# Query projection prologue: first token block normalised in halves, first four query tiles reordered by operand part, high half of x taken from PSUM by ScalarE

A Trainium2 kernel in raw Bass, reviewed for correctness before it was run.

## The reference

~~~python
import numpy as np
import jax
import jax.numpy as jnp
def _softmax(x, axis=-1):
    return jax.nn.softmax(x, axis=axis)
def _gelu(x):
    return jax.nn.gelu(x, approximate=True)
def _silu(x):
    return jax.nn.silu(x)
def _sigmoid(x):
    return jax.nn.sigmoid(x)
def _layernorm(x, axis=-1, eps=1e-05):
    m = jnp.mean(x, axis=axis, keepdims=True)
    v = jnp.var(x, axis=axis, keepdims=True)
    return (x - m) / jnp.sqrt(v + eps)
def _scatter_add(tgt, idx, src, axis=0):
    return tgt.at[idx].add(src)
def _segment_sum(src, seg, n):
    return jax.ops.segment_sum(src, seg, n)
kernel_name = 'mk_perceiver_d1_seqx_r2_850773'
def setup_inputs(seed: int=0):
    np.random.seed(seed)
    _w = jnp.asarray
    def _rec_inputs():
        import jax
        import jax.numpy as jnp
        _rk = jax.random.key(seed)
        x = -0.0002928 + 1 * jax.random.normal(jax.random.fold_in(_rk, 1), (64, 32, 512), jnp.float32)
        _lenS = 32 - jax.random.randint(jax.random.fold_in(_rk, 7), (64,), 0, max(1, 32 // 4) + 1, jnp.int32)
        _lenS2 = 257 - jax.random.randint(jax.random.fold_in(_rk, 8), (64,), 0, max(1, 257 // 4) + 1, jnp.int32)
        _ctx_1024P = jax.random.normal(jax.random.fold_in(_rk, 11), (64, 16, 512), jnp.float32)
        _ctx_1024c = jax.random.dirichlet(jax.random.fold_in(_rk, 511), 0.3 * jnp.ones((16,), jnp.float32), (64, 257))
        _ctx_1024t = jnp.einsum('bsk,bkd->bsd', _ctx_1024c, _ctx_1024P)
        _ctx_1024t = _ctx_1024t * jax.lax.rsqrt(jnp.mean(jnp.square(_ctx_1024t)) + 1e-12) * 0.953939
        ctx_1024 = 4.13588e-05 + 0.999923 * (_ctx_1024t + 0.3 * jax.random.normal(jax.random.fold_in(_rk, 611), (64, 257, 512), jnp.float32))
        return (x, ctx_1024)
    x, ctx_1024 = _rec_inputs()
    def _L0_xattn_setup():
        import jax, jax.numpy as jnp
        import numpy as np
        DIM = 512
        NUM_HEADS = 16
        DIM_HEAD = 64
        INNER = NUM_HEADS * DIM_HEAD
        SCALE = DIM_HEAD ** (-0.5)
        def _layernorm(x, gamma, beta, eps=1e-05):
            mu = jnp.mean(x, axis=-1, keepdims=True)
            var = jnp.mean(jnp.square(x - mu), axis=-1, keepdims=True)
            return (x - mu) * jax.lax.rsqrt(var + eps) * gamma + beta
        key = jax.random.key(seed)
        ks = jax.random.split(key, 8)
        B, SQ, SK = (2, 1024, 2048)
        x = jax.random.normal(ks[0], (B, SQ, DIM), dtype=jnp.float32)
        context = jax.random.normal(ks[1], (B, SK, DIM), dtype=jnp.float32)
        ln_gamma = jnp.ones((DIM,), jnp.float32)
        ln_beta = jnp.zeros((DIM,), jnp.float32)
        w_q = jax.random.normal(ks[2], (DIM, INNER), dtype=jnp.float32) / np.sqrt(DIM)
        w_kv = jax.random.normal(ks[3], (DIM, 2 * INNER), dtype=jnp.float32) / np.sqrt(DIM)
        w_out = jax.random.normal(ks[4], (INNER, DIM), dtype=jnp.float32) / np.sqrt(INNER)
        b_out = jnp.zeros((DIM,), jnp.float32)
        gate = jnp.array([0.5], jnp.float32)
        return {'x': x, 'context': context, 'ln_gamma': ln_gamma, 'ln_beta': ln_beta, 'w_q': w_q, 'w_kv': w_kv, 'w_out': w_out, 'b_out': b_out, 'gate': gate}
    _L0_xattn_all = _L0_xattn_setup()
    _L0_xattn_in = {k: v for k, v in _L0_xattn_all.items() if k in ('ln_gamma', 'ln_beta', 'w_q', 'w_kv', 'w_out', 'b_out', 'gate')}
    del _L0_xattn_all
    def _L0_attn_setup():
        import jax, jax.numpy as jnp
        import numpy as np
        DIMS = 512
        HEADS = 16
        HEAD_DIM = DIMS // HEADS
        key = jax.random.key(seed)
        k_x, k_q, k_k, k_v = jax.random.split(key, 4)
        scale = 1.0 / np.sqrt(DIMS)
        return {'input_seq_embs': jax.random.normal(k_x, (4, 2048, DIMS), dtype=jnp.float32), 'W_Q': jax.random.normal(k_q, (DIMS, DIMS), dtype=jnp.float32) * scale, 'W_K': jax.random.normal(k_k, (DIMS, DIMS), dtype=jnp.float32) * scale, 'W_V': jax.random.normal(k_v, (DIMS, DIMS), dtype=jnp.float32) * scale}
    _L0_attn_all = _L0_attn_setup()
    _L0_attn_in = {k: v for k, v in _L0_attn_all.items() if k in ('W_Q', 'W_K', 'W_V')}
    del _L0_attn_all
    def _L0_ffn_setup():
        import jax, jax.numpy as jnp
        import numpy as np
        DIM = 512
        HIDDEN = 1536
        SCALE = 1.0 / 127.0
        def _dequant(w_int, dtype):
            return w_int.astype(dtype) * jnp.asarray(SCALE, dtype)
        key = jax.random.key(seed)
        k_x, k_g, k_u, k_d = jax.random.split(key, 4)
        x = jax.random.normal(k_x, (4, 1024, DIM), dtype=jnp.float32)
        w_gate = jax.random.randint(k_g, (HIDDEN, DIM), -127, 128, dtype=jnp.int32)
        w_up = jax.random.randint(k_u, (HIDDEN, DIM), -127, 128, dtype=jnp.int32)
        w_down = jax.random.randint(k_d, (DIM, HIDDEN), -127, 128, dtype=jnp.int32)
        return {'x': x, 'w_gate': w_gate, 'w_up': w_up, 'w_down': w_down}
    _L0_ffn_all = _L0_ffn_setup()
    _L0_ffn_in = {k: v for k, v in _L0_ffn_all.items() if k in ('w_gate', 'w_up', 'w_down')}
    del _L0_ffn_all
    return {'x': x, 'ctx_1024': ctx_1024, 'L0_xattn_ln_gamma': _L0_xattn_in['ln_gamma'], 'L0_xattn_ln_beta': _L0_xattn_in['ln_beta'], 'L0_xattn_w_q': _L0_xattn_in['w_q'], 'L0_xattn_w_kv': _L0_xattn_in['w_kv'], 'L0_xattn_w_out': _L0_xattn_in['w_out'], 'L0_xattn_b_out': _L0_xattn_in['b_out'], 'L0_xattn_gate': _L0_xattn_in['gate'], 'L0_attn_W_Q': _L0_attn_in['W_Q'], 'L0_attn_W_K': _L0_attn_in['W_K'], 'L0_attn_W_V': _L0_attn_in['W_V'], 'L0_ffn_w_gate': _L0_ffn_in['w_gate'], 'L0_ffn_w_up': _L0_ffn_in['w_up'], 'L0_ffn_w_down': _L0_ffn_in['w_down']}
def reference(x, ctx_1024, L0_xattn_ln_gamma, L0_xattn_ln_beta, L0_xattn_w_q, L0_xattn_w_kv, L0_xattn_w_out, L0_xattn_b_out, L0_xattn_gate, L0_attn_W_Q, L0_attn_W_K, L0_attn_W_V, L0_ffn_w_gate, L0_ffn_w_up, L0_ffn_w_down):
    import jax
    import jax.numpy as jnp
    def _L0_xattn_ref(x, context, ln_gamma, ln_beta, w_q, w_kv, w_out, b_out, gate):
        import jax, jax.numpy as jnp
        import numpy as np
        DIM = 512
        NUM_HEADS = 16
        DIM_HEAD = 64
        INNER = NUM_HEADS * DIM_HEAD
        SCALE = DIM_HEAD ** (-0.5)
        def _layernorm(x, gamma, beta, eps=1e-05):
            mu = jnp.mean(x, axis=-1, keepdims=True)
            var = jnp.mean(jnp.square(x - mu), axis=-1, keepdims=True)
            return (x - mu) * jax.lax.rsqrt(var + eps) * gamma + beta
        B, SQ, _ = x.shape
        SK = context.shape[1]
        xn = _layernorm(x, ln_gamma, ln_beta)
        q = (xn @ w_q).reshape(B, SQ, NUM_HEADS, DIM_HEAD)
        kv = context @ w_kv
        k, v = jnp.split(kv, 2, axis=-1)
        k = k.reshape(B, SK, NUM_HEADS, DIM_HEAD)
        v = v.reshape(B, SK, NUM_HEADS, DIM_HEAD)
        scores = jnp.einsum('bqhd,bkhd->bhqk', q * SCALE, k)
        attn = jax.nn.softmax(scores, axis=-1)
        out = jnp.einsum('bhqk,bkhd->bqhd', attn, v).reshape(B, SQ, INNER)
        out = out @ w_out + b_out
        return out * jnp.tanh(gate[0])
    def _L0_attn_ref(input_seq_embs, W_Q, W_K, W_V):
        import jax, jax.numpy as jnp
        import numpy as np
        DIMS = 512
        HEADS = 16
        HEAD_DIM = DIMS // HEADS
        B, L, d = input_seq_embs.shape
        H, hd = (HEADS, HEAD_DIM)
        Q = (input_seq_embs @ W_Q.T).reshape(B, L, H, hd)
        K = (input_seq_embs @ W_K.T).reshape(B, L, H, hd)
        V = (input_seq_embs @ W_V.T).reshape(B, L, H, hd)
        sK = jax.nn.softmax(jnp.swapaxes(K, -1, -2), axis=-1)
        tran_V = jnp.einsum('bldh,blhe->blde', sK, V)
        out = jnp.einsum('blhd,blde->blhe', jax.nn.softmax(Q, axis=-1), tran_V)
        return out.reshape(B, L, d)
    def _L0_ffn_ref(x, w_gate, w_up, w_down):
        import jax, jax.numpy as jnp
        import numpy as np
        DIM = 512
        HIDDEN = 1536
        SCALE = 1.0 / 127.0
        def _dequant(w_int, dtype):
            return w_int.astype(dtype) * jnp.asarray(SCALE, dtype)
        wg = _dequant(w_gate, x.dtype)
        wu = _dequant(w_up, x.dtype)
        wd = _dequant(w_down, x.dtype)
        gate = jnp.einsum('bsd,hd->bsh', x, wg)
        up = jnp.einsum('bsd,hd->bsh', x, wu)
        h = jax.nn.silu(gate) * up
        return jnp.einsum('bsh,dh->bsd', h, wd)
    x = x + _L0_xattn_ref(_layernorm(x, axis=-1), ctx_1024, L0_xattn_ln_gamma, L0_xattn_ln_beta, L0_xattn_w_q, L0_xattn_w_kv, L0_xattn_w_out, L0_xattn_b_out, L0_xattn_gate)
    x = x + _L0_attn_ref(_layernorm(x, axis=-1), L0_attn_W_Q, L0_attn_W_K, L0_attn_W_V)
    x = x + _L0_ffn_ref(_layernorm(x, axis=-1), L0_ffn_w_gate, L0_ffn_w_up, L0_ffn_w_down)
    return x
_drawn_inputs = setup_inputs
def setup_inputs(seed=0):
    import zlib
    import numpy as np
    out = dict(_drawn_inputs(seed))
    spreads = {'L0_xattn_ln_gamma': (1.0, 0.55),
     'L0_xattn_ln_beta': (0.0, 0.578),
     'L0_xattn_b_out': (0.0, 0.1)}
    factors = {}
    for name, (base, spread) in spreads.items():
        noise = np.random.default_rng([zlib.crc32(name.encode()), seed]).standard_normal(out[name].shape)
        drawn = base * np.exp(spread * noise) if base else spread * noise
        out[name] = jnp.asarray(drawn.astype(out[name].dtype))
    for name, factor in factors.items():
        out[name] = (out[name] * factor).astype(out[name].dtype)
    return out
~~~

## The kernel before

This version passed the check below.

Parts that the change does not touch are left out, as marked.

~~~python
from contextlib import ExitStack
from dataclasses import dataclass
import concourse.bass as bass
from concourse import mybir
ALU = mybir.AluOpType
ACT = mybir.ActivationFunctionType
F32 = mybir.dt.float32
F32R = mybir.dt.float32r
AX_X = mybir.AxisListType.X
P = 128
EPS = 1e-5
class Count:
    def __init__(self, sem, per, credit=0):
        self.sem, self.per, self.credit = sem, per, credit
    def at(self, turn, n):
        first = turn if isinstance(turn, int) else turn.min_val
        assert first * self.per + self.credit + n > 0
        return turn * self.per + (self.credit + n)
class Chain:
    def __init__(self, eng, sem, turn, per, before=0):
        self.eng, self.sem, self.turn, self.per, self.n = eng, sem, turn, per, before
    def step(self, ins):
        self.n += 1
        ins.then_inc(self.sem, 1)
        self.eng.wait_ge(self.sem, self.turn * self.per + self.n)
class Scope:
    def __init__(self, nc, ctx, name):
        self.nc, self.ctx, self.name = nc, ctx, name
    def sb(self, name, shape, dt=F32):
        return self.ctx.enter_context(self.nc.sbuf_tensor(f"{self.name}_{name}", shape, dt, align_bytes=64))
    def pair(self, name, shape):
        return self.sb(name + "_hi", shape, F32R), self.sb(name + "_lo", shape, F32R)
    def psum(self):
        return self.ctx.enter_context(self.nc.psum_tensor(f"{self.name}_ps", [P, 8, 512], F32))
    def sem(self, name):
        return self.ctx.enter_context(self.nc.semaphore(f"{self.name}_{name}"))
# ... lines 37 to 44 left out
class WeightSplit:
    RING = 6
    def __init__(self, s, pieces, width, dt=F32, scale=1.0):
        self.pieces, self.scale = pieces, scale
        self.raw = [s.sb(f"raw{i}", [P, width], dt) for i in range(self.RING)]
        self.loaded = [s.sem(f"w_loaded{i}") for i in range(self.RING)]
        self.hi_done, self.lo_done = s.sem("w_hi_done"), s.sem("w_lo_done")
    def load(self, eng, numbers):
        for n in numbers:
            if n >= self.RING:
                eng.wait_ge(self.lo_done, n - self.RING + 1)
            eng.dma_start(self.raw[n % self.RING][:, :], self.pieces[n][0]).then_inc(self.loaded[n % self.RING], 16)
    def round(self, act, numbers):
        for n in numbers:
            act.wait_ge(self.loaded[n % self.RING], 16 * (n // self.RING + 1))
            act.activation(self.pieces[n][1], self.raw[n % self.RING][:, :], ACT.Copy, scale=self.scale)\
                .then_inc(self.hi_done, 1)
    def split(self, dve, numbers):
        for n in numbers:
            dve.wait_ge(self.loaded[n % self.RING], 16 * (n // self.RING + 1))
            dve.wait_ge(self.hi_done, n + 1)
            dve.scalar_tensor_tensor(self.pieces[n][2], self.raw[n % self.RING][:, :], self.scale,
                                     f32(self.pieces[n][1]), ALU.mult, ALU.subtract).then_inc(self.lo_done, 1)
def norm_moments(dve, chain, src, stats, moments, shifted, tiles, asked, loaded=None):
    for i in range(tiles):
        if loaded:
            dve.wait_ge(loaded[i], 16)
        ins = dve.bn_stats(stats[:, i, :], src[:, i, :])
    chain.step(ins)
    dve.memset(shifted[:, 0:tiles], EPS)
    for i in range(tiles):
        ins = dve.bn_aggr(moments[:, i, :], stats[:, i, :])
    chain.step(ins)
    dve.tensor_tensor(shifted[:, 0:tiles], shifted[:, 0:tiles], moments[:, 0:tiles, 1], ALU.add)\
        .then_inc(asked.sem, 1)
def norm_scale(dve, dst, src, moments, rstd, tiles):
    for i in range(tiles):
        ins = dve.tensor_scalar(dst[:, i, :], src[:, i, :], moments[:, i, 0:1], rstd[:, i:i + 1],
                                ALU.subtract, ALU.mult)
    return ins
def project_queries(nc, ahead, q_stored, x, gamma, beta, wq, q_dram, identity, scale):
    tokens, dim = x.shape
    inner = wq.shape[1]
    DC, PAIRS, TT = dim // P, inner // P, 4
    N = TT * P
    TURNS = tokens // N
    with ExitStack() as ctx:
        s = Scope(nc, ctx, "q")
        w = s.pair("wq", [P, DC * inner])
        wsrc = wq.rearrange("(c p) n -> c p n", p=P)
        pieces = []
        for h in range(inner // dim):
            for c in range(DC):
                a = c * inner + h * dim
                pieces.append((wsrc[c, :, h * dim:(h + 1) * dim], w[0][:, a:a + dim], w[1][:, a:a + dim]))
        weights = WeightSplit(s, pieces, dim)
        wt = [t[:, :].rearrange("p (c n) -> p c n", c=DC) for t in w]
        xin, xn, xn2 = s.sb("xin", [P, TT, dim]), s.sb("xn", [P, TT, dim]), s.sb("xn2", [P, TT, dim])
        stats, moments = s.sb("stats", [P, TT, 6]), s.sb("moments", [P, TT, 2])
        shifted, rstd, power = s.sb("shifted", [P, TT]), s.sb("rstd", [P, TT]), s.sb("power", [P, TT])
        ident = s.sb("ident", [P, P])
        g, b = s.sb("gamma", [P, DC]), s.sb("beta", [P, DC])
        affine = s.sb("affine", [P, DC, N])
        xT = [s.pair(f"xT{i}", [P, DC, N]) for i in range(2)]
        q = s.sb("q", [P, PAIRS, N])
        ps = s.psum()
        x_first = [s.sem(f"x_first{i}") for i in range(TT)]
        once, x_loaded = s.sem("once"), s.count("x_loaded", 16)
        normed, early = s.count("normed", 1), s.sem("early")
        DVE_STEPS, SCALED = 5, 3
        dve_chain = s.sem("dve_chain")
        var_ready, rstd_done, power_set = s.count("var_ready", 2), s.count("rstd_done", 2), s.sem("power_set")
        turned, affine_done = s.count("turned", DC), s.count("affine_done", DC, 0)
        xhi_done, xlo_done = s.count("xhi_done", DC), s.count("xlo_done", DC)
        q_ready, q_done = s.count("q_ready", PAIRS), s.count("q_done", PAIRS)
        block = ctx.enter_context(nc.Block())
        @block.sync
        def _(sp):
            def load(tokens_of):
                sp.dma_start(xin[:, :, :], x[tokens_of, :].rearrange("(i p) d -> p i d", p=P))\
                    .then_inc(x_loaded.sem, 16)
            for i in range(TT):
                sp.dma_start(xin[:, i, :], x[i * P:(i + 1) * P, :]).then_inc(x_first[i], 16)
            sp.sem_inc(x_loaded.sem, 16)
            sp.dma_start(ident[:, :], identity).then_inc(once, 16)
            sp.dma_start(g[:, :], gamma).then_inc(once, 16)
            sp.dma_start(b[:, :], beta).then_inc(once, 16)
            weights.load(sp, range(len(pieces)))
            sp.wait_ge(normed.sem, normed.at(0, 1))
            load(bass.ds(N, N))
            sp.dma_start(ahead.wk[:, :, :], ahead.wk_src).then_inc(early, 16)
            sp.dma_start(ahead.w_v[:, :, :], ahead.wv_src).then_inc(early, 16)
            sp.dma_start(ahead.raw_T[:, :, :], ahead.T_src).then_inc(early, 16)
            sp.dma_start(ahead.raw_n[:, :, :], ahead.n_src).then_inc(early, 16)
            for t in range(1, TURNS - 1):
                sp.wait_ge(normed.sem, normed.at(t, 1))
                load(slice(t * N + N, t * N + 2 * N))
            for done in q_stored:
                sp.wait_ge(done.sem, done.at(0, 16))
            sp.dma_start(ahead.q[:, :, :], q_dram[:, :, 0:P]).then_inc(early, 16)
            sp.wait_ge(early, 80)
        @block.gpsimd
        def _(pool):
            pool.memset(power[:, :], -0.5).then_inc(power_set, 1)
            pool.wait_ge(power_set, 1)
            for t in range(TURNS):
                for k in range(2):
                    pool.wait_ge(var_ready.sem, var_ready.at(t, k + 1))
                    pool.tensor_tensor(rstd[:, :], shifted[:, :], power[:, :], ALU.pow).then_inc(rstd_done.sem, 1)
                    if t == 0:
                        if k == 0:
                            pool.wait_ge(dve_chain, SCALED)
                        else:
                            pool.wait_ge(normed.sem, normed.at(0, 1))
                        for n in range(2) if k == 0 else range(2, len(pieces)):
                            pool.wait_ge(weights.hi_done, n + 1)
                            pool.tensor_tensor(pieces[n][2], weights.raw[n % weights.RING][:, :], f32(pieces[n][1]),
                                               ALU.subtract).then_inc(weights.lo_done, 1)
        @block.vector
        def _(dve):
            def normalise(t, chain):
                if t > 0:
                    dve.wait_ge(x_loaded.sem, x_loaded.at(t, 16))
                norm_moments(dve, chain, xin, stats, moments, shifted, TT, var_ready,
                             x_first if t == 0 else None)
                dve.wait_ge(rstd_done.sem, rstd_done.at(t, 1))
                chain.step(norm_scale(dve, xn, xin, moments, rstd, TT))
                norm_moments(dve, chain, xn, stats, moments, shifted, TT, var_ready)
                dve.wait_ge(rstd_done.sem, rstd_done.at(t, 2))
                norm_scale(dve, xn2, xn, moments, rstd, TT).then_inc(normed.sem, 1)
            def split_x(t):
                if t == 0:
                    dve.wait_ge(once, 48)
                for c in range(DC):
                    dve.wait_ge(turned.sem, turned.at(t, c + 1))
                    dve.tensor_scalar(affine[:, c, :], ps[:, c, :], g[:, c:c + 1], b[:, c:c + 1],
                                      ALU.mult, ALU.add).then_inc(affine_done.sem, 1)
                for c in range(DC):
                    dve.wait_ge(xhi_done.sem, xhi_done.at(t, c + 1))
                    dve.tensor_tensor(xT[t % 2][1][:, c, :], affine[:, c, :], f32(xT[t % 2][0][:, c, :]), ALU.subtract)\
                        .then_inc(xlo_done.sem, 1)
            for t in range(TURNS):
                normalise(t, Chain(dve, dve_chain, t, DVE_STEPS))
                split_x(t)
        @block.scalar
        def _(act):
            for done in q_stored:
                act.sem_inc(done.sem, 16)
            weights.round(act, range(len(pieces)))
            def high_x(t):
                for c in range(DC):
                    act.wait_ge(affine_done.sem, affine_done.at(t, c + 1))
                    act.activation(xT[t % 2][0][:, c, :], affine[:, c, :], ACT.Copy).then_inc(xhi_done.sem, 1)
            high_x(0)
            for t in range(TURNS):
                def store(m):
                    act.wait_ge(q_done.sem, q_done.at(t, 2 * m + 2))
                    act.dma_start(q_dram[:, 2 * m:2 * m + 2, t * N:t * N + N], q[:, 2 * m:2 * m + 2, :])\
                        .then_inc(q_stored[m].sem, 16)
                for j in range(PAIRS):
                    act.wait_ge(q_ready.sem, q_ready.at(t, j + 1))
                    if j % 2 == 0:
                        act.wait_ge(q_stored[j // 2].sem, q_stored[j // 2].at(t, 0))
                    act.activation(q[:, j, :], ps[:, 4 + j % 4, :], ACT.Copy, scale=scale).then_inc(q_done.sem, 1)
                    if j % 2 == 0 and j > 0:
                        store(j // 2 - 1)
                    if j == 5 and t + 1 < TURNS:
                        high_x(t + 1)
                store(PAIRS // 2 - 1)
        @block.tensor
        def _(pe):
            def turn_x(t):
                pe.wait_ge(normed.sem, normed.at(t, 1))
                for c in range(DC):
                    if t > 0:
                        pe.wait_ge(affine_done.sem, affine_done.at(t - 1, c + 1))
                    for i in range(TT):
                        mm = pe.transpose(ps[:, c, i * P:(i + 1) * P], xn2[:, i, c * P:(c + 1) * P], ident[:, :])
                    mm.then_inc(turned.sem, 1)
            pe.wait_ge(once, 48)
            turn_x(0)
            for t in range(TURNS):
                for j in range(PAIRS):
                    if t > 0 or j >= 4:
                        pe.wait_ge(q_done.sem, q_done.at(t, j - 3))
                    if j == 5 and t + 1 < TURNS:
                        turn_x(t + 1)
                    for c in range(DC):
                        if t == 0 and j % 4 == 0:
                            pe.wait_ge(weights.lo_done, j + c + 1)
                        if j == 0:
                            pe.wait_ge(xlo_done.sem, xlo_done.at(t, c + 1))
                        mm = three(pe, ps[:, 4 + j % 4, :], [a[:, c, j * P:(j + 1) * P] for a in wt],
                                   [a[:, c, :] for a in xT[t % 2]], c == 0, c == DC - 1)
                    mm.then_inc(q_ready.sem, 1)
def cross_attention(nc, ctx, ps, ident, hw, ahead, q_stored, ctx_nat, ctx_T, last_T, q_dram, v_dram, o_hi, o_lo, identity, heads):
    B, SK, dim = ctx_nat.shape
    inner = v_dram.shape[1]
    DC, PAIRS = dim // P, inner // P
    tokens = q_dram.shape[2]
    SQ = tokens // B
    GB = P // SQ
    TURNS = B // GB
    Q_TURNS = tokens // (4 * P)
    KT = SK // P
    SKE = SK + 1
    HT = P // SQ
    TILES = heads // HT
    BLOCKS = KT * P // SQ
    HE = inner // heads
    assert SK == KT * P + 1 and TILES == 4 and DC == 4 and KT == 2 and 2 * HE == P
    s = Scope(nc, ctx, "x")
    wk, w_v, q, raw_n, raw_T = ahead.wk, ahead.w_v, ahead.q, ahead.raw_n, ahead.raw_T
    fold = hw.fold
    mix = s.sb("mix", [P, DC, GB, heads * SQ])
    cn = [s.pair(f"cn{i}", [P, KT, dim]) for i in range(2)]
    cT = hw.cT
    prob = s.sb("prob", [P, TILES, SKE])
    pT = [s.pair(f"pT{i}", [P, KT, heads * SQ]) for i in range(2)]
    last_p = s.sb("last_p", [P, TILES, GB, SQ])
    last_v = s.sb("last_v", [P, inner])
    last_z, last_t = s.sb("last_z", [P, TILES, SQ]), s.sb("last_t", [P, TILES, SQ])
    own = s.sb("own", [P, GB])
    o = s.pair("o", [P, PAIRS // 2, P])
    blocks = s.sb("blocks", [P, BLOCKS, TILES, SQ])
    prob_T = s.sb("prob_T", [P, KT, heads * SQ])
    negmax, total, share = s.sb("negmax", [P, TILES]), s.sb("total", [P, TILES]), s.sb("share", [P, TILES])
    S_BANK, M_BANK = (0, 1, 2, 5), (6, 7)
    O_BANK = (6, 7)
    A, B2, C = (0, 1), (2, 5), (3, 4)
    FOLD_BANK = (A, B2, C, A, B2, C, C, B2)
    FOLD_AFTER = {3: 2, 4: 4, 5: 6, 6: 12, 7: 10}
    FIRST_FOLD_BANK = (A, B2, C, M_BANK, A, B2, C, M_BANK)
    FIRST_FOLD_AFTER = {4: 2, 5: 4, 6: 6, 7: 8}
# ... lines 279 to 301 left out
    RING, PIECES = len(slots), len(hw.pieces)
    w_loaded = [s.sem(f"w_loaded{i}") for i in range(RING)]
    w_hi_done, w_lo_done = s.sem("w_hi_done"), [s.sem("w_lo_pool"), s.sem("w_lo_dve")]
    def w_low(eng, numbers):
        for n in numbers:
            eng.wait_ge(w_hi_done, n + 1)
# ... lines 308 to 318 left out
    def sync(sp, first_loads):
# ... lines 320 to 324 left out
        def exchange(t, b):
            sp.wait_ge(turned.sem, turned.at(t, (b + 1) * TILES))
            for g in range(HT):
                sp.dma_start(prob_T[:, :, g * P:(g + 1) * P],
# ... lines 329 to 332 left out
        def load_v(t):
            sp.wait_ge(o_ready.sem, o_ready.at(t, 0))
            for g in range(HT):
                dst = last_v[g * SQ:g * SQ + GB, :].rearrange("b (i g e) -> b i g e", g=HT, e=HE)[:, :, g, :]
                src = v_dram[bass.ds(t * GB, GB), :].rearrange("b (i g e) -> b i g e", g=HT, e=HE)[:, :, g, :]
                sp.dma_start(dst, src).then_inc(v_loaded.sem, 16)
        def store_out(t, m):
            sp.wait_ge(o_lo_done.sem, o_lo_done.at(t, m + 1))
            for dst, src in zip((o_hi, o_lo), o):
                sp.dma_start(dst[4 * m:4 * m + 4, :, bass.ds(t * P, P)].rearrange("j p n -> p j n"), f32(src[:, :, :]))\
                    .then_inc(o_stored.sem, 16)
        def load_w(numbers):
            for n in numbers:
                if n == 0:
# ... lines 347 to 392 left out
        for done in (q_loaded, T_loaded, n_loaded):
            sp.sem_inc(done.sem, 16)
        sp.dma_start(ident[:, :], identity).then_inc(ident_loaded, 16)
        sp.dma_start(lT, last_T.rearrange("(c p) b -> p c b", p=P)).then_inc(l_loaded, 16)
        for g in range(HT):
# ... lines 398 to 407 left out
        for done in q_stored:
            sp.wait_ge(done.sem, done.at(Q_TURNS, 0))
        sp.wait_ge(v_stored, 16)
        with sp.Fori(0, TURNS - 1) as t:
            turn(t, True)
        turn(TURNS - 1, False)
    def gpsimd(pool, first_bias):
        def low_T(t, b):
            pool.wait_ge(Thi_done.sem, Thi_done.at(t, b + 1))
            pool.tensor_tensor(cT[b % 2][1][:, :, 0:SK], raw_T[:, :, :], f32(cT[b % 2][0][:, :, 0:SK]),
                               ALU.subtract).then_inc(Tlo_done.sem, 1)
        def low_n(t, b):
            pool.wait_ge(nhi_done.sem, nhi_done.at(t, b + 1))
            pool.tensor_tensor(cn[b % 2][1][:, :, :], raw_n[:, :, :], f32(cn[b % 2][0][:, :, :]),
                               ALU.subtract).then_inc(nlo_done.sem, 1)
        def normalise(t, b):
            for i in range(TILES):
# ... lines 425 to 461 left out
    def tensor(pe):
# ... lines 463 to 487 left out
        def first_scores(t, ahead, i):
            pe.wait_ge(fold_lo.sem, fold_lo.at(t, 2 * PAIRS * ahead + ((8, 8, 16, 16) if ahead else (10, 10, 12, 16))[i]))
            if i == 0:
                pe.wait_ge(Tlo_done.sem, Tlo_done.at(t, GB * ahead + 1))
# ... lines 492 to 567 left out
    def vector(dve, first_bias):
# ... lines 569 to 572 left out
        def invert(t, b, i):
            dve.wait_ge(exp_done.sem, exp_done.at(t, b * TILES + i + 1))
            dve.reciprocal(share[:, i:i + 1], total[:, i:i + 1]).then_inc(share_done.sem, 1)
        def turn_tiles(t, b, tiles):
            for i in tiles:
                dve.wait_ge(probs_ready.sem, probs_ready.at(t, b * TILES + i + 1))
                dve.transpose(blocks[:, :, i, :], prob[:, i, 0:KT * P].rearrange("p (k n) -> p k n", n=SQ))\
                    .then_inc(turned.sem, 1)
        def first_softmax(t, b):
            for i in range(TILES):
# ... lines 583 to 597 left out
        def low_fold(t, ahead, j):
            for h in range(2):
# ... lines 600 to 602 left out
                dve.tensor_tensor(lo, ps[:, fold_order(ahead, j)[0][h], :].rearrange("p (c n) -> p c n", n=SQ), f32(hi),
                                  ALU.subtract).then_inc(fold_lo.sem, 1)
        def keep_last(t):
            dve.wait_ge(last_ready.sem, last_ready.at(t, GB))
# ... lines 607 to 609 left out
            dve.tensor_tensor(last_p[:, :, :, :],
                              last_t[:, :, :].rearrange("p i (b q) -> p i b q", b=1).to_broadcast([P, TILES, GB, SQ]),
                              own[:, :].rearrange("p (i b q) -> p i b q", i=1, q=1).to_broadcast([P, TILES, GB, SQ]),
                              ALU.mult).then_inc(last_kept.sem, 1)
        def low_out(t, m):
            dve.wait_ge(o_hi_done.sem, o_hi_done.at(t, m + 1))
            dve.tensor_tensor(o[1][:, :, :], ps[:, O_BANK[m], :].rearrange("p (j n) -> p j n", n=P),
                              f32(o[0][:, :, :]), ALU.subtract).then_inc(o_lo_done.sem, 1)
        def turn(t, more):
            row_max(t, 1, 0)
# ... lines 620 to 700 left out
    def scalar(act, first_tanh):
        def high_T(t, b):
            act.wait_ge(T_loaded.sem, T_loaded.at(t, 16 * (b + 1)))
            if b >= 2:
                act.wait_ge(scores_ready.sem, scores_ready.at(t, (b - 1) * TILES))
            act.activation(cT[b % 2][0][:, :, 0:SK], raw_T[:, :, :], ACT.Copy).then_inc(Thi_done.sem, 1)
        def high_n(t, b):
            act.wait_ge(n_loaded.sem, n_loaded.at(t, 16 * (b + 1)))
            if b >= 2:
                act.wait_ge(mixed.sem, mixed.at(t, (b - 1) * DC))
            act.activation(cn[b % 2][0][:, :, :], raw_n[:, :, :], ACT.Copy).then_inc(nhi_done.sem, 1)
        def exps(t, b, tiles):
            for i in tiles:
                act.wait_ge(max_done.sem, max_done.at(t, b * TILES + i + 1))
                if b > 0:
                    act.wait_ge(turned.sem, turned.at(t, (b - 1) * TILES + i + 1))
                    if i == 0:
                        act.wait_ge(last_ready.sem, last_ready.at(t, b))
                act.activation(prob[:, i, 0:SK], ps[:, S_BANK[i], 0:SK], ACT.Exp,
                               bias=negmax[:, i:i + 1], accum_out=total[:, i:i + 1]).then_inc(exp_done.sem, 1)
        def high_probs(t, b):
            if b >= 2:
                act.wait_ge(mixed.sem, mixed.at(t, (b - 1) * DC))
            act.wait_ge(moved.sem, moved.at(t, 16 * HT * (b + 1)))
            for k in range(KT):
                act.activation(pT[b % 2][0][:, k, :], prob_T[:, k, :], ACT.Copy).then_inc(pT_hi.sem, 1)
        def high_fold(t, ahead, j):
            act.wait_ge(fold_ready.sem, fold_ready.at(t, PAIRS * ahead + j + 1))
            for h in range(2):
                act.activation(of_head(fold[0], 2 * j + h),
                               ps[:, fold_order(ahead, j)[0][h], :].rearrange("p (c n) -> p c n", n=SQ), ACT.Copy)\
                    .then_inc(fold_hi.sem, 1)
        def w_high(numbers):
            for n in numbers:
                act.wait_ge(w_loaded[n % RING], 16 * (n // RING + 1))
                if n == 0:
                    act.wait_ge(scores_ready.sem, scores_ready.at(TURNS - 1, GB * TILES))
                act.activation(hw.pieces[n][1], slots[n % RING], ACT.Copy).then_inc(w_hi_done, 1)
        def high_out(t, m):
            act.wait_ge(o_ready.sem, o_ready.at(t, m + 1))
# ... lines 741 to 787 left out
        for done in q_stored:
            act.wait_ge(done.sem, done.at(Q_TURNS, 0))
        high_n(0, 0)
        high_T(0, 2)
        act.wait_ge(v_ready, 2)
        act.activation(all_last, ps[0:B, M_BANK[0]:M_BANK[0] + 2, :], ACT.Copy).then_inc(v_copied, 1)
        act.wait_ge(v_copied, 1)
        act.dma_start(v_dram.rearrange("b (h n) -> b h n", h=2), all_last).then_inc(v_stored, 16)
# ... lines 796 to 803 left out
class Ahead:
    def __init__(self, nc, ctx, ctx_nat, ctx_T, wkT, wv, turn):
# ... lines 806 to 808 left out
        DC, PAIRS, KT = dim // P, inner // P, SK // P
# ... lines 810 to 852 left out
def heads_and_mlp(nc, ctx, ps, ident, start, cross, ahead, hw, x, bias, gate, o_hi, o_lo, x2, identity, same_token, wg, wu, wd, out, scale):
    tokens, dim = x.shape
    PAIRS, DC, TT = o_hi.shape[0], dim // P, 4
    TURNS = tokens // (TT * P)
    H, HD = 16, dim // 16
    R, G, GT = P // HD, 4, 8
    hidden = wg.shape[1]
    HC, N, LAST = hidden // P, TT * P, TURNS * TT - 1
# ... lines 861 to 892 left out
    CHUNKS, PER = hidden // dim, dim // P
# ... lines 894 to 923 left out
    FIRST, RING, SOON = gate_up_at[0], len(raw), 3
    LATER = {k: range(a, b) for k, (a, b) in enumerate(((8, 10), (10, 16), (16, 22), (22, 28), (28, 34), (34, 36)))}
    assert FIRST == 8 and len(pieces) == 36
    Y, Q, XT, K, OUT, V, VT, DOTS = 0, 0, 1, 2, 2, 3, 3, 4
    once, power_set, tanh_done, bias_done = s.sem("once"), s.sem("power_set"), s.sem("tanh_done"), s.sem("bias_done")
    in_loaded = [s.count(f"in_loaded{i}", 48 * TT // 2) for i in range(2)]
    NORM_STEPS, SOFTMAX_STEPS = 2, 5
    DVE_STEPS = (NORM_STEPS + SOFTMAX_STEPS) * TT
    DVE_BEFORE = 3 * NORM_STEPS + 2 * SOFTMAX_STEPS - 3
# ... lines 933 to 960 left out
    M_XT, GATE, UP = 4, 4, 5
# ... lines 962 to 965 left out
    def all_steps(eng, step):
# ... lines 967 to 971 left out
        for n in range((TURNS - 2) * TT + 2, LAST + 1):
            step((n - 2) // TT, n - (n - 2) // TT * TT)
    def first_loads(sp, part):
        c, last = cross, cross.last
        if part == 0:
            sp.wait_ge(c.mixed.sem, c.mixed.at(last, 3 * c.mixed.per // c.batches))
            sp.wait_ge(c.turned.sem, c.turned.at(last, c.turned.per))
            sp.wait_ge(c.last_ready.sem, c.last_ready.at(last, c.batches))
        sp.wait_ge(c.o_stored.sem, c.o_stored.at(part + 1, 0))
        load(sp, 0, part)
        if part == 1:
            sp.wait_ge(c.mixed.sem, c.mixed.at(last, c.mixed.per))
            for dst, src in ((mask[:, :], same_token), (gated_bias[:, :], bias.partition_broadcast(P)),
                             (gate_b[:, :], gate.partition_broadcast(P))):
                sp.dma_start(dst, src).then_inc(once, 16)
    def load(sp, t, i):
        n = t * (TT * P) + i * P
        for dst, src in zip(oT[i % 2], (o_hi, o_lo)):
            sp.dma_start(f32(dst[:, :, :]), src[:, :, bass.ds(n, P)].rearrange("j p n -> p j n"))\
                .then_inc(in_loaded[i % 2].sem, 16)
        sp.dma_start(xin[i % 2][:, :], x[bass.ds(n, P), :]).then_inc(in_loaded[i % 2].sem, 16)
    def sync(sp):
        def step(t, i):
            if tile_of(t, i) == 10:
                for done in x2_stored:
                    sp.wait_ge(done.sem, done.at(1, 0))
                load_rows(m_xn, 0, m_x_loaded)
            if there(t, i + 2) and i >= 0:
# ... lines 1000 to 1010 left out
            if tile_of(t, i) == 10:
                load_w(range(FIRST, FIRST + RING))
        def load_w(numbers):
            for n in numbers:
                if n == 0:
                    for done in cross.w_lo_done:
                        sp.wait_ge(done, len(hw.pieces) // 2)
                if RING <= n < FIRST + RING:
                    sp.wait_ge(first_lo, n - RING + 1)
                elif n >= FIRST + RING:
                    sp.wait_ge(w_lo, n - RING - FIRST + 1)
                if n == gate_up_at[1] + 4:
                    sp.wait_ge(x2_stored[0].sem, x2_stored[0].at(TURNS, 0))
                sp.dma_start(raw[n % RING][:, :], pieces[n][0]).then_inc(w_loaded[n % RING], 16)
        def load_rows(dst, of_turn, done):
            sp.dma_start(dst[:, :, :], x2[bass.ds(of_turn * N, N), :].rearrange("(i p) d -> p i d", p=P))\
                .then_inc(done.sem, 16)
        def turn(t, more):
            sp.wait_ge(stored.sem, stored.at(t, 0))
            load_rows(y, t, y_loaded)
            if tile_of(t, 0) == 0:
                load_w(range(FIRST + RING, len(pieces)))
                for done in x2_stored:
                    sp.wait_ge(done.sem, done.at(TURNS, 0))
            if more:
                sp.wait_ge(m_turned.sem, m_turned.at(t, DC))
# ... lines 1037 to 1048 left out
    def add_bias(pool, t, i):
        pool.wait_ge(in_loaded[i % 2].sem, in_loaded[i % 2].at(t, 48 * (i // 2 + 1)))
        pool.tensor_tensor(xin[i % 2][:, :], xin[i % 2][:, :], gated_bias[:, :], ALU.add).then_inc(biased.sem, 1)
    def first_rows(pool):
        pool.wait_ge(bias_done, 1)
        add_bias(pool, 0, 0)
        add_bias(pool, 0, 1)
    def gpsimd(pool):
        def step(t, i):
            if there(t, i + 1):
                pool.wait_ge(var_ready.sem, var_ready.at(t, i + 2))
                pool.tensor_tensor(rstd[:, :], shifted[:, :], power[:, 0:1], ALU.pow).then_inc(rstd_done.sem, 1)
            if there(t, i + 2) and i >= 0:
                add_bias(pool, t, i + 2)
# ... lines 1063 to 1069 left out
            if tile_of(t, i) == 12:
                spread(0)
        def first_low(numbers):
            for n in numbers:
                pool.wait_ge(first_hi, n + 1)
                pool.tensor_tensor(pieces[n][2], raw[n % RING][:, :].bitcast(F32), f32(pieces[n][1]), ALU.subtract)\
                    .then_inc(first_lo, 1)
        def spread(t):
            pool.wait_ge(m_var_ready.sem, m_var_ready.at(t, 1))
            pool.tensor_tensor(m_rstd[:, :], m_shifted[:, :], power[:, :], ALU.pow).then_inc(m_rstd_done.sem, 1)
        pool.sem_inc(x2_done.sem, 4)
        for done in x2_stored:
            pool.sem_inc(done.sem, 16)
        pool.memset(power[:, :], -0.5).then_inc(power_set, 1)
        pool.wait_ge(power_set, 1)
        all_steps(pool, step)
# ... lines 1086 to 1088 left out
    def tensor(pe):
        def project(t, i, k, bank, done):
            for c in range(DC):
                mm = three(pe, ps[:, bank, :], [a[:, c * P:(c + 1) * P] for a in xT],
                           [a[c] for a in w3[k]], c == 0, c == DC - 1)
            mm.then_inc(done.sem, 1)
        def step(t, i):
            if tile_of(t, i) == 0:
                add_out(t, 1, DOTS)
            if there(t, i):
                pe.wait_ge(normed.sem, normed.at(t, i + 1))
                for c in range(DC):
                    mm = pe.transpose(ps[:, XT, c * P:(c + 1) * P], xn[:, 0, c * P:(c + 1) * P], ident[:, :])
# ... lines 1102 to 1106 left out
            if there(t, i):
                pe.wait_ge(xlo_done.sem, xlo_done.at(t, i + 1))
                pe.wait_ge(o_done.sem, o_done.at(t, i - 1))
                if tile_of(t, i) == 0:
# ... lines 1111 to 1135 left out
        def weights_done(pieces):
            for done in cross.w_lo_done:
                pe.wait_ge(done, pieces // 2)
        def add_out(t, i, bank):
            pe.wait_ge(in_loaded[i % 2].sem, in_loaded[i % 2].at(t, 48 * (i // 2 + 1)))
# ... lines 1141 to 1175 left out
        def first(t):
            return isinstance(t, int) and t == 0
        def gate_up(t, k, half):
            if first(t) and half == 0 and k == 0:
                pe.wait_ge(first_lo, FIRST)
# ... lines 1181 to 1186 left out
            for c in range(DC):
                if k == 0 and half == 0:
                    pe.wait_ge(m_xlo.sem, m_xlo.at(t, c + 1))
                mm = three(pe, ps[:, bank + 2 * (k % 2), :], [a[:, c, col] for a in w[n]],
                           [a[:, c, :] for a in m_xT], c == 0, c == DC - 1)
            mm.then_inc(done.sem, 1)
        def down(t, k):
            pe.wait_ge(hlo_done.sem, hlo_done.at(t, k + 1))
# ... lines 1195 to 1237 left out
    def first_tanh(act):
        act.wait_ge(once, 48)
        act.activation(tanh_b[:, :], gate_b[:, :], ACT.Tanh).then_inc(tanh_done, 1)
    def scalar(act):
        def step(t, i):
            if there(t, i):
                act.wait_ge(x_turned.sem, x_turned.at(t, i + 1))
                act.activation(xT[0][:, :], ps[:, XT, :], ACT.Copy).then_inc(xhi_done.sem, 1)
            if tile_of(t, i) == LAST:
                high_rows(0, 0, XT)
# ... lines 1248 to 1253 left out
            if there(t, i):
                for src, shift, done in ((ks, k_shift, k_exp), (qs, q_shift, q_exp)):
                    act.wait_ge(shift.sem, shift.at(t, i + 1))
                    act.activation(src[:, :], src[:, :], ACT.Exp).then_inc(done.sem, 1)
                    if tile_of(t, i) == LAST:
                        high_rows(0, 2 if src is ks else 3, XT)
        def keep_v(t, i):
            act.wait_ge(v_turned.sem, v_turned.at(t, i))
            act.activation(v_rows[:, :, :, :], ps[:, VT, :].rearrange("p (g r e) -> p g r e", g=G, r=R), ACT.Copy)\
                .then_inc(rows_done.sem, 1)
        def first_high(numbers):
            for n in numbers:
                scaled = raw[n % RING][:, :].bitcast(F32)
                act.wait_ge(w_loaded[n % RING], 16 * (n // RING + 1))
                act.activation(scaled, raw[n % RING][:, :], ACT.Copy, scale=scale).then_inc(first_scaled, 1)
                act.wait_ge(first_scaled, n + 1)
                act.activation(pieces[n][1], scaled, ACT.Copy).then_inc(first_hi, 1)
        def high_w(numbers):
            for n in numbers:
                act.wait_ge(w_loaded[n % RING], 16 * (n // RING + 1))
                act.activation(pieces[n][1], raw[n % RING][:, :], ACT.Copy, scale=scale).then_inc(w_hi, 1)
        def high_rows(of_turn, c, bank):
            act.wait_ge(m_turned.sem, m_turned.at(of_turn, c + 1))
            act.activation(m_xT[0][:, c, :], ps[:, bank, :], ACT.Copy).then_inc(m_xhi.sem, 1)
        def turn(t, more):
            for k in range(HC):
# ... lines 1280 to 1286 left out
                if k >= 2:
                    act.wait_ge(down_done.sem, down_done.at(t, k - 1))
                act.activation(h[k % 2][0][:, :], h32[:, :], ACT.Copy).then_inc(hhi_done.sem, 1)
                if tile_of(t, 0) == 0:
                    high_w(LATER.get(k, ()))
# ... lines 1292 to 1301 left out
    def first_bias(dve):
        dve.wait_ge(once, 48)
        dve.wait_ge(tanh_done, 1)
        dve.tensor_scalar(gated_bias[:, :], gated_bias[:, :], tanh_b[:, 0:1], None, ALU.mult).then_inc(bias_done, 1)
    def vector(dve):
        def by_head(ap):
# ... lines 1308 to 1323 left out
        def shift_q(t, i, chain):
            dve.wait_ge(q_ready.sem, q_ready.at(t, i + 1))
            chain.step(dve.tensor_reduce(qmax[:, :], by_head(ps[:, Q, :]), AX_X, ALU.max))
            dve.tensor_tensor(by_head(qs[:, :]), by_head(ps[:, Q, :]), each_head(qmax[:, :]), ALU.subtract)\
# ... lines 1328 to 1498 left out
def build(nc, x, ctx_nat, ctx_T, last_T, gamma, beta, wq, wkT, wv, w_out, b_out, gate, aq, ak, av, wg, wu, wd,
# ... lines 1500 to 1502 left out
    B = ctx_nat.shape[0]
    def scratch(name, shape, dt=F32):
        return nc.dram_tensor(name, shape, dt, kind="Internal").ap()
# ... lines 1506 to 1509 left out
    HEADS = 16
# ... lines 1511 to 1545 left out
def kernel(**inputs):
# ... lines 1547 to 1580 left out
    aps = {k: nc.dram_tensor(k, v.shape, mybir.dt.from_np(v.dtype), kind="ExternalInput").ap() for k, v in laid.items()}
    out = nc.dram_tensor("out", [B * SQ, dim], F32, kind="ExternalOutput").ap()
# ... lines 1583 to 1586 left out
~~~

## The change

The change shortens the start of `project_queries`. The first 512 tokens are normalised in two halves, so that VectorE, GpSimd and TensorE overlap, and the low weight parts are computed without waiting for the whole normalisation. ScalarE applies gamma and beta itself while reading the transposed rows from PSUM, so the high part of x no longer waits for VectorE's `affine`. The first four query tiles run their high-by-high products as soon as those operands exist, then the low-weight products, then the low-x products.

~~~diff
--- before.py
+++ after.py
@@ -112,8 +112,11 @@
         once, x_loaded = s.sem("once"), s.count("x_loaded", 16)
         normed, early = s.count("normed", 1), s.sem("early")
         DVE_STEPS, SCALED = 5, 3
         dve_chain = s.sem("dve_chain")
+        HALVES = [(slice(h * TT // 2, (h + 1) * TT // 2)) for h in range(2)]
+        first_chain, half_var, half_rstd = s.sem("first_chain"), s.sem("half_var"), s.sem("half_rstd")
+        half_normed = s.sem("half_normed")
         var_ready, rstd_done, power_set = s.count("var_ready", 2), s.count("rstd_done", 2), s.sem("power_set")
         turned, affine_done = s.count("turned", DC), s.count("affine_done", DC, 0)
         xhi_done, xlo_done = s.count("xhi_done", DC), s.count("xlo_done", DC)
         q_ready, q_done = s.count("q_ready", PAIRS), s.count("q_done", PAIRS)
@@ -129,9 +132,9 @@
             sp.dma_start(ident[:, :], identity).then_inc(once, 16)
             sp.dma_start(g[:, :], gamma).then_inc(once, 16)
             sp.dma_start(b[:, :], beta).then_inc(once, 16)
             weights.load(sp, range(len(pieces)))
-            sp.wait_ge(normed.sem, normed.at(0, 1))
+            sp.wait_ge(half_normed, 2)
             load(bass.ds(N, N))
             sp.dma_start(ahead.wk[:, :, :], ahead.wk_src).then_inc(early, 16)
             sp.dma_start(ahead.w_v[:, :, :], ahead.wv_src).then_inc(early, 16)
             sp.dma_start(ahead.raw_T[:, :, :], ahead.T_src).then_inc(early, 16)
@@ -146,33 +149,71 @@
         @block.gpsimd
         def _(pool):
             pool.memset(power[:, :], -0.5).then_inc(power_set, 1)
             pool.wait_ge(power_set, 1)
-            for t in range(TURNS):
+            def low_weights(numbers):
+                for n in numbers:
+                    pool.wait_ge(weights.hi_done, n + 1)
+                    pool.tensor_tensor(pieces[n][2], weights.raw[n % weights.RING][:, :], f32(pieces[n][1]),
+                                       ALU.subtract).then_inc(weights.lo_done, 1)
+            for k in range(2):
+                for h, half in enumerate(HALVES):
+                    pool.wait_ge(half_var, 2 * k + h + 1)
+                    pool.tensor_tensor(rstd[:, half], shifted[:, half], power[:, half], ALU.pow).then_inc(half_rstd, 1)
+                    if k == 0 and h == 1:
+                        low_weights(range(1))
+            pool.sem_inc(var_ready.sem, 2)
+            pool.sem_inc(rstd_done.sem, 2)
+            low_weights(range(1, len(pieces)))
+            for t in range(1, TURNS):
                 for k in range(2):
                     pool.wait_ge(var_ready.sem, var_ready.at(t, k + 1))
                     pool.tensor_tensor(rstd[:, :], shifted[:, :], power[:, :], ALU.pow).then_inc(rstd_done.sem, 1)
-                    if t == 0:
-                        if k == 0:
-                            pool.wait_ge(dve_chain, SCALED)
-                        else:
-                            pool.wait_ge(normed.sem, normed.at(0, 1))
-                        for n in range(2) if k == 0 else range(2, len(pieces)):
-                            pool.wait_ge(weights.hi_done, n + 1)
-                            pool.tensor_tensor(pieces[n][2], weights.raw[n % weights.RING][:, :], f32(pieces[n][1]),
-                                               ALU.subtract).then_inc(weights.lo_done, 1)
         @block.vector
         def _(dve):
             def normalise(t, chain):
-                if t > 0:
-                    dve.wait_ge(x_loaded.sem, x_loaded.at(t, 16))
-                norm_moments(dve, chain, xin, stats, moments, shifted, TT, var_ready,
-                             x_first if t == 0 else None)
+                dve.wait_ge(x_loaded.sem, x_loaded.at(t, 16))
+                norm_moments(dve, chain, xin, stats, moments, shifted, TT, var_ready)
                 dve.wait_ge(rstd_done.sem, rstd_done.at(t, 1))
                 chain.step(norm_scale(dve, xn, xin, moments, rstd, TT))
                 norm_moments(dve, chain, xn, stats, moments, shifted, TT, var_ready)
                 dve.wait_ge(rstd_done.sem, rstd_done.at(t, 2))
                 norm_scale(dve, xn2, xn, moments, rstd, TT).then_inc(normed.sem, 1)
+            def first_rows():
+                steps = 0
+                def done(ins):
+                    nonlocal steps
+                    steps += 1
+                    ins.then_inc(first_chain, 1)
+                    dve.wait_ge(first_chain, steps)
+                def spread(src, half):
+                    tiles = range(half.start, half.stop)
+                    for i in tiles:
+                        if src is xin:
+                            dve.wait_ge(x_first[i], 16)
+                        ins = dve.bn_stats(stats[:, i, :], src[:, i, :])
+                    done(ins)
+                    dve.memset(shifted[:, half], EPS)
+                    for i in tiles:
+                        ins = dve.bn_aggr(moments[:, i, :], stats[:, i, :])
+                    done(ins)
+                    dve.tensor_tensor(shifted[:, half], shifted[:, half], moments[:, half, 1], ALU.add).then_inc(half_var, 1)
+                def scale(dst, src, half, number):
+                    dve.wait_ge(half_rstd, number)
+                    for i in range(half.start, half.stop):
+                        ins = dve.tensor_scalar(dst[:, i, :], src[:, i, :], moments[:, i, 0:1], rstd[:, i:i + 1],
+                                                ALU.subtract, ALU.mult)
+                    return ins
+                for half in HALVES:
+                    spread(xin, half)
+                for h, half in enumerate(HALVES):
+                    done(scale(xn, xin, half, h + 1))
+                    spread(xn, half)
+                for h, half in enumerate(HALVES):
+                    scale(xn2, xn, half, h + 3).then_inc(half_normed, 1)
+                dve.wait_ge(half_normed, 2)
+                dve.sem_inc(normed.sem, 1)
+                dve.sem_inc(dve_chain, DVE_STEPS)
             def split_x(t):
                 if t == 0:
                     dve.wait_ge(once, 48)
                 for c in range(DC):
@@ -182,9 +223,11 @@
                 for c in range(DC):
                     dve.wait_ge(xhi_done.sem, xhi_done.at(t, c + 1))
                     dve.tensor_tensor(xT[t % 2][1][:, c, :], affine[:, c, :], f32(xT[t % 2][0][:, c, :]), ALU.subtract)\
                         .then_inc(xlo_done.sem, 1)
-            for t in range(TURNS):
+            first_rows()
+            split_x(0)
+            for t in range(1, TURNS):
                 normalise(t, Chain(dve, dve_chain, t, DVE_STEPS))
                 split_x(t)
         @block.scalar
         def _(act):
@@ -192,10 +235,12 @@
                 act.sem_inc(done.sem, 16)
             weights.round(act, range(len(pieces)))
             def high_x(t):
                 for c in range(DC):
-                    act.wait_ge(affine_done.sem, affine_done.at(t, c + 1))
-                    act.activation(xT[t % 2][0][:, c, :], affine[:, c, :], ACT.Copy).then_inc(xhi_done.sem, 1)
+                    act.wait_ge(turned.sem, turned.at(t, c + 1))
+                    act.activation(xT[t % 2][0][:, c, :], ps[:, c, :], ACT.Identity, scale=g[:, c:c + 1],
+                                   bias=b[:, c:c + 1]).then_inc(xhi_done.sem, 1)
+            act.wait_ge(once, 48)
             high_x(0)
             for t in range(TURNS):
                 def store(m):
                     act.wait_ge(q_done.sem, q_done.at(t, 2 * m + 2))
@@ -215,23 +260,49 @@
         def _(pe):
             def turn_x(t):
                 pe.wait_ge(normed.sem, normed.at(t, 1))
                 for c in range(DC):
-                    if t > 0:
-                        pe.wait_ge(affine_done.sem, affine_done.at(t - 1, c + 1))
+                    pe.wait_ge(affine_done.sem, affine_done.at(t - 1, c + 1))
+                    pe.wait_ge(xhi_done.sem, xhi_done.at(t - 1, c + 1))
                     for i in range(TT):
                         mm = pe.transpose(ps[:, c, i * P:(i + 1) * P], xn2[:, i, c * P:(c + 1) * P], ident[:, :])
                     mm.then_inc(turned.sem, 1)
+            def turn_first():
+                for h, half in enumerate(HALVES):
+                    pe.wait_ge(half_normed, h + 1)
+                    for c in range(DC):
+                        for i in range(half.start, half.stop):
+                            mm = pe.transpose(ps[:, c, i * P:(i + 1) * P], xn2[:, i, c * P:(c + 1) * P], ident[:, :])
+                        if h == 1:
+                            mm.then_inc(turned.sem, 1)
+            def first_products():
+                for part in range(2):
+                    for c in range(DC):
+                        if part == 0:
+                            pe.wait_ge(weights.hi_done, c + 1)
+                            pe.wait_ge(xhi_done.sem, xhi_done.at(0, c + 1))
+                        else:
+                            pe.wait_ge(weights.lo_done, c + 1)
+                        for j in range(4):
+                            pe.matmul(ps[:, 4 + j, :], wt[part][:, c, j * P:(j + 1) * P], xT[0][0][:, c, :],
+                                      start=part == 0 and c == 0, stop=False)
+                for j in range(4):
+                    for c in range(DC):
+                        if j == 0:
+                            pe.wait_ge(xlo_done.sem, xlo_done.at(0, c + 1))
+                        mm = pe.matmul(ps[:, 4 + j, :], wt[0][:, c, j * P:(j + 1) * P], xT[0][1][:, c, :],
+                                       start=False, stop=c == DC - 1)
+                    mm.then_inc(q_ready.sem, 1)
             pe.wait_ge(once, 48)
-            turn_x(0)
+            turn_first()
+            first_products()
             for t in range(TURNS):
-                for j in range(PAIRS):
-                    if t > 0 or j >= 4:
-                        pe.wait_ge(q_done.sem, q_done.at(t, j - 3))
+                for j in range(4 if t == 0 else 0, PAIRS):
+                    pe.wait_ge(q_done.sem, q_done.at(t, j - 3))
                     if j == 5 and t + 1 < TURNS:
                         turn_x(t + 1)
                     for c in range(DC):
-                        if t == 0 and j % 4 == 0:
+                        if t == 0 and j == 4:
                             pe.wait_ge(weights.lo_done, j + c + 1)
                         if j == 0:
                             pe.wait_ge(xlo_done.sem, xlo_done.at(t, c + 1))
                         mm = three(pe, ps[:, 4 + j % 4, :], [a[:, c, j * P:(j + 1) * P] for a in wt],
~~~

## The check

The check is the build for the chip, then a run in the instruction-level simulator with its race detector on. The run must end, and the outputs must be finite and agree with the reference within bounds. The ways it can end:

A. it passes
B. a data race: two accesses to the same memory (SBUF, PSUM or DRAM) that nothing orders, a PSUM bank conflict among them
C. a semaphore race: a wait that different increments can meet, or an increment or clear that is not ordered with a wait and can change what the wait sees
D. deadlock or hang: instructions wait on each other for ever, whether the build finds the cycle, the simulator stops, or the run times out
E. NaN or inf turns up in an output or on the way
F. wrong values: finite, but they differ from the reference by more than the check allows
G. a read of memory that was never written or still holds another tile's data, or an access out of bounds
H. the build refuses the kernel: no space, an operand or instruction that the hardware rules do not allow, or a check of the builder such as low-precision accumulation
I. the chip stops the program with an error

## The review, before the run

Sizes: `TT=4`, `DC=4`, `PAIRS=8`, `TURNS=4`, eight weight pieces in a ring of six. `HALVES` is `slice(0,2)` and `slice(2,4)`.

**First rows, VectorE against GpSimd.** `half_var` takes values 1 to 4 in the order (x, half 0), (x, half 1), (xn, half 0), (xn, half 1). GpSimd waits for `2 * k + h + 1` in that same order. VectorE waits for `half_rstd` 1, 2, 3, 4 before each `scale`.
- `shifted[:, half]` is rewritten only after the matching `half_rstd` wait.
- `rstd[:, half]` is rewritten only after `done(scale(xn, ...))`.
- `stats` and `moments` pass through `done`, which waits on `first_chain`. Safe.

**Counts carried into turn 1.**
- `dve_chain` gets 5, `normed` 1, and `var_ready` and `rstd_done` 2 each.
- Turn 1 then waits for 6, 2, 3 and 3. `var_ready` at 3 needs both the GpSimd credit and the VectorE increment, so no other set of increments meets it.
- `q_ready` gets 4 from `first_products` and 4 from j = 4..7, which is 8 per turn.

**Weights and progress.**
- Loads 6 and 7 need `lo_done` 1 and 2. GpSimd gives the first inside its opening loop and the second right after it, and neither depends on TensorE.
- ScalarE finishes `weights.round` and then waits for `turned`, which needs only `once` and `half_normed`.
- At j = 5 TensorE transposes before its product, and ScalarE reaches `high_x(1)` after that product. No cycle.

**Reused buffers.**
- `xin` is reloaded after `half_normed` 2, by which time both `xn` scales have been waited on.
- `xn2` of turn 1 is written after `split_x(0)` saw all four `turned`.
- Banks 0..3 are rewritten after both `affine_done` and `xhi_done` of the previous turn.
- Banks 4..7 each hold one open group, with `start` only at part 0, c 0. Safe.

**Operands and numerics.** `g` and `b` are `[P,1]` slices behind `act.wait_ge(once, 48)`. `Identity` takes pointer scale and bias. A rounding difference between the two affines falls into the low part, since it is `affine` minus the stored high part.

**`affine`, the place that deserves the least trust.** VectorE writes `affine[:, c, :]` with `.then_inc(affine_done.sem, 1)`. In the next loop of `split_x` it reads the same bytes in `dve.tensor_tensor(xT[t % 2][1][:, c, :], affine[:, c, :], ...)`.
- The only wait before that read is `dve.wait_ge(xhi_done.sem, xhi_done.at(t, c + 1))`.
- Before the change, ScalarE raised `xhi_done` only after `act.wait_ge(affine_done.sem, ...)`, so the wait carried the completion of the write back to VectorE.
- Now ScalarE waits for `turned` instead, and `turned(t)` needs at most `affine_done(t - 1)`. No chain joins the write of turn t to its read, in any of the four turns.
- Three VectorE instructions lie between write and read, which helps the timing but is not an ordering. The VectorE page of the Trainium skill says the pipeline drain does not make a same-engine read-after-write safe.
- The rest of the kernel self-waits in such cases: `Chain.step`, `power_set`, `first_scaled`, and the new `done`. The `power_set` wait stands even though a long `var_ready` wait follows it. This suggests the detector wants a semaphore at any distance.

**Banks 0 to 3, second doubt.** VectorE's `tensor_scalar` and ScalarE's `Identity` both read `ps[:, c, :]` after the same `turned` value, and neither waits for the other. The PSUM page of the Trainium skill counts a ScalarE read beside a VectorE read of one bank and quadrant as a collision. Formerly only VectorE read these banks. Whether the simulator flags two reads is less certain, but it would be the same class of failure.

Values would probably come out right if neither were reported.

Chances: A 0.14, B 0.78, C 0.02, D 0.02, E 0.005, F 0.01, G 0.005, H 0.015, I 0.005.

Forecast: B

## The result

The version failed with a data race.

~~~text
PsumBankConflict: PSUM bank conflict (core 0): Activation READ(q_ps) and the earlier DVE READ(q_ps) both use PSUM bank 0, partitions 0-31, and nothing orders them: the earlier instruction is DVE instruction #33 and engine Activation is only synchronized with DVE instructions through #32. Two engines may not access one 2048-byte PSUM bank within the same 32-partition quadrant at the same time, reads included and whether or not their bytes overlap (here partitions 0-127 on DVE and 0-127 on Activation): the bank is one single-ported RAM per partition and the hardware does not arbitrate. On trn2 the NEFF runs to completion and NRT reports TRAINIUM_NC_ERROR_TYPE_PSUM_COLLISION (NRT_EXEC_COMPLETED_WITH_ERR, code 1004), a colliding read can return corrupted data and a colliding Activation or DVE write is mostly dropped; measured for every pairing of a PE write, an Activation read or write and a DVE read or write in one block, clean across quadrants and across banks. Order the two with a semaphore wait, or put them on different banks. (neuron-cc's scheduler fences such pairs, in a pass concourse does not run; Tile serializes the accesses to each PSUM bank.)
Prior Instruction I-185 : DVE TensorScalarPtr wait:S[q_turned]>=1 out=[dt.float32@q_affine_set:[[2048, 128], [1, 512]]] in=[dt.float32@q_ps_set:[[4096, 128], [1, 512]], dt.float32@q_gamma_set:[[4, 128], [1, 1]], dt.float32@q_beta_set:[[4, 128], [1, 1]]] op0=AluOpType.mult reverse0=False op1=AluOpType.add reverse1=False apply_transpose=False is_tensor_scalar_addr=False is_scalar_tensor_tensor=False is_tensor_tensor_scan=False negate_second_output=False  update:S[q_affine_done]++1
Current Instruction I-380 : ACT Activation wait:S[q_turned]>=1 out=[dt.float32r@q_xT0_hi_set:[[2048, 128], [1, 512]]] in=[dt.float32@q_ps_set:[[4096, 128], [1, 512]], dt.float32@q_beta_set:[[4, 128], [1, 1]], dt.float32@q_gamma_set:[[4, 128], [1, 1]], 0] func=ActivationFunctionType.Identity  update:S[q_xhi_done]++1
~~~

## The repair

A later version passed the same check. Against the failing version:

~~~diff
--- before.py
+++ after.py
@@ -211,23 +211,23 @@
                 for h, half in enumerate(HALVES):
                     scale(xn2, xn, half, h + 3).then_inc(half_normed, 1)
                 dve.wait_ge(half_normed, 2)
                 dve.sem_inc(normed.sem, 1)
                 dve.sem_inc(dve_chain, DVE_STEPS)
             def split_x(t):
                 if t == 0:
                     dve.wait_ge(once, 48)
                 for c in range(DC):
-                    dve.wait_ge(turned.sem, turned.at(t, c + 1))
+                    dve.wait_ge(xhi_done.sem, xhi_done.at(t, c + 1))
                     dve.tensor_scalar(affine[:, c, :], ps[:, c, :], g[:, c:c + 1], b[:, c:c + 1],
                                       ALU.mult, ALU.add).then_inc(affine_done.sem, 1)
+                dve.wait_ge(affine_done.sem, affine_done.at(t, DC))
                 for c in range(DC):
-                    dve.wait_ge(xhi_done.sem, xhi_done.at(t, c + 1))
                     dve.tensor_tensor(xT[t % 2][1][:, c, :], affine[:, c, :], f32(xT[t % 2][0][:, c, :]), ALU.subtract)\
                         .then_inc(xlo_done.sem, 1)
             first_rows()
             split_x(0)
             for t in range(1, TURNS):
                 normalise(t, Chain(dve, dve_chain, t, DVE_STEPS))
                 split_x(t)
         @block.scalar
         def _(act):
~~~

## Why

**Fault.** In `split_x`, VectorE reads one bank of `ps` behind `dve.wait_ge(turned.sem, turned.at(t, c + 1))`, in `dve.tensor_scalar(affine[:, c, :], ps[:, c, :], ...)`. The change gives ScalarE its own read of the same bank in `high_x`. That read stands behind `act.wait_ge(turned.sem, turned.at(t, c + 1))`, in `act.activation(xT[t % 2][0][:, c, :], ps[:, c, :], ACT.Identity, ...)`.

Both engines are released by the same increment from TensorE, and neither waits for the other. Before the change ScalarE read `affine` in SBUF behind `affine_done`, so VectorE was the only reader of banks 0 to 3.

**How the message arises.** Both instructions in the report wait on `S[q_turned]>=1`. `turned` counts `DC` = 4 per turn, so a value of 1 means turn 0, c = 0, which is bank 0. Each access covers 128 partitions and 512 fp32 values, 2048 bytes, the whole bank.

The instruction number fits if waits and `sem_inc` are not counted and numbering starts at 1:
- Each `spread` issues 2 `bn_stats`, 1 `memset`, 2 `bn_aggr` and 1 `tensor_tensor`, so 6. Two on `xin` make 12.
- Two rounds of `scale` into `xn` (2) plus `spread` (6) bring this to 28.
- Two scales into `xn2` (2 each) bring it to 32.
- The `tensor_scalar` of `split_x(0)` at c = 0 is then number 33.

ScalarE's knowledge of VectorE runs through `half_normed`, then TensorE's `pe.wait_ge(half_normed, h + 1)`, then `turned`. That chain ends at the last `xn2` scale, number 32. This matches "only synchronized with DVE instructions through #32".

By the same lines, c = 1 to 3 and the later turns have the same unordered pair. The run reports only the first.

**Repair.** The curing line is `dve.wait_ge(xhi_done.sem, xhi_done.at(t, c + 1))`, which replaces the wait on `turned` in the first loop. `xhi_done` rises when ScalarE has finished reading bank c, so the two reads are now one after the other. The `turned` condition still holds, because ScalarE waited for it first. No cycle arises, since `high_x` no longer waits for `affine_done`. This is a real ordering, at the price that VectorE waits for ScalarE on each bank.

TensorE's refill of the bank was already safe: `turn_x` waits for both `affine_done` and `xhi_done` of the previous turn.

Deleting `dve.wait_ge(xhi_done.sem, ...)` from the second loop changes nothing in the ordering, because the first loop has by then waited for all four values.

The added `dve.wait_ge(affine_done.sem, affine_done.at(t, DC))` has nothing to do with the reported bank. It orders VectorE's write of `affine` before its own read of it. The change had removed that order when ScalarE stopped waiting for `affine_done`.

**Not settled.** No run shows whether the detector would also have reported `affine` with only the bank conflict cured (not run). The failing run does not show whether the values would have been right.

## On a chip

Yes, harm is to be expected if the two reads overlap in time: the PSUM page of the Trainium skill records a ScalarE read beside a VectorE read of one bank and quadrant as raising `PSUM_COLLISION` on every measured execute, with the run ending in status 1004 and colliding readers mostly getting wrong data. Both reads here cover all of bank 0 and are released by the same semaphore value, so nothing in the code keeps them from overlapping; in turn 0 ScalarE must first finish `weights.round`, and no run shows how often they would overlap. This kernel itself was not run on a chip.

## The review in hindsight

The letter was right, and the failing pair was named exactly: "VectorE's `tensor_scalar` and ScalarE's `Identity` both read `ps[:, c, :]` after the same `turned` value, and neither waits for the other." The comparison "Formerly only VectorE read these banks" is the step that finds it.

The ranking was the flaw. The review put most weight on the missing order between the write and read of `affine`, and left the bank as a second doubt with "Whether the simulator flags two reads is less certain". Two things already spoke against that doubt: the check lists a PSUM bank conflict among the data races, and the page the review cited counts reads against reads as a collision.

Order of execution decides as well. The two reads of bank 0 come before any read of `affine`, so a detector that stops at the first conflict it meets in execution reports the bank, even if both are faults.

The remark that values "would probably come out right" can hold for the simulated run; on a chip, by that page, colliding reads mostly return wrong data, if the two reads overlap in time.

The `affine` doubt was reasonable: the repair adds a wait at just that place. No run shows a report for it.

## What to carry to other kernels

When a second engine is moved from an SBUF copy to reading the PSUM source directly, list every engine that touches that bank and look for a wait between each pair, two readers included. Two engines released by the same producer semaphore are not ordered with each other by that wait. When a wait is replaced, also ask which other order it carried: here the wait on `affine_done` had placed ScalarE after VectorE's read of the bank, and had linked VectorE's own write of `affine` to its later read.
